# A change to a kernel

A Trainium2 kernel in raw Bass for eight cores. Each change is traced through the code before it is run; then its result is given, and at the end why.

## The kernel

This version passes the check below. Parts that the changes do not touch are left out, as marked.

~~~python
import concourse.bass as bass
from concourse import mybir
from contextlib import ExitStack
F32 = mybir.dt.float32
F32R = mybir.dt.float32r
U8 = mybir.dt.uint8
I32 = mybir.dt.int32
ALU = mybir.AluOpType
ACT = mybir.ActivationFunctionType
AX = mybir.AxisListType
CORES = 8
P = 128
SEQS, SEQ, D, DC = 64 // CORES, 64, 128, 96
TILES = SEQS * SEQ // P
COLS = TILES * P
GROUPS = 2
TG = TILES // GROUPS
GC = TG * P
EPS = 1e-5
A0, F0, A1, F1, A2, F2, A3, F3 = PHASES = range(8)
ATTENTION = (A0, A1, A2, A3)
# ... lines 22 to 26 left out
PAIRS2 = HEADS2 // 2
KEYS3 = 2 * SEQ
MASKED = 1e30
EXPERTS = {F0: 32, F1: 8, F2: 8, F3: 4}
TOP = {F0: 6, F1: 2, F2: 2, F3: 2}
SHARED = {F0: 1, F1: 2, F2: 1}
# ... lines 33 to 39 stand in the diff
Q3 = E3 * HID3 // P
ROUTER_AT = {F0: slice(0, 32), F1: slice(32, 40), F2: slice(40, 48), F3: slice(48, 52)}
# ... lines 42 to 46 left out
PIECES = {F0: 4, F1: 3, F2: 2}
START = {(A0, 0): 0, (A0, 1): 12, (A1, 0): 33, (A1, 1): 50, (A2, 0): 68.3, (A2, 1): 86.5, (A3, 0): 98, (A3, 1): 115.4,
         (F0, 0): 10.5, (F0, 1): 27, (F1, 0): 45, (F1, 1): 62, (F2, 0): 79, (F2, 1): 97.2, (F3, 0): 113, (F3, 1): 128}
LOOP = {(F0, 0): 13.2, (F0, 1): 30.3, (F1, 0): 47.6, (F1, 1): 65.8, (F2, 0): 86.3, (F2, 1): 103.4}
CONTEXT, EARLY = 23, -11
class Signal:
    def __init__(self, sem, counts):
        self.sem, self.counts, self.start = sem, counts, {}
# ... lines 55 to 59 left out
    def value(self, p, g, n):
        return self.start[p, g] + n
    def ended(self, p, g):
        return self.start[p, g] + self.counts[p]
class Steps:
    def __init__(self, signal, p, g, n=0):
        self.sem, self.counted, self.p, self.g, self.n = signal.sem, signal, p, g, n
# ... lines 67 to 69 left out
    def value(self):
        return self.counted.value(self.p, self.g, self.n)
    def ended(self):
        assert self.n == self.counted.counts[self.p], (self.p, self.n)
class Once:
    def __init__(self, sem):
        self.sem, self.n = sem, 0
# ... lines 77 to 79 left out
    def value(self):
        return self.n
def in_turn(*programs):
    at = [[next(program), i] for i, program in enumerate(programs)]
# ... lines 84 to 89 left out
def build(nc, A, out):
    with ExitStack() as ctx:
        K = allocate(nc, ctx, A, out)
        block = ctx.enter_context(nc.Block())
        @block.sync
        def _(sp):
            sync_program(nc, sp, K)
        @block.gpsimd
        def _(pool):
            pool_program(nc, pool, K)
        @block.scalar
        def _(act):
            scalar_program(nc, act, K)
        @block.vector
        def _(dve):
            vector_program(nc, dve, K)
        @block.tensor
        def _(pe):
            tensor_program(nc, pe, K)
class Kernel:
    pass
LN_STEPS = {p: 2 * TG + 1 for p in PHASES} | {F3: 2 * TG + 4}
# ... lines 112 to 117 stand in the diff
    def sb(name, shape, dt=F32):
        return ctx.enter_context(nc.sbuf_tensor(name, shape, dt))
    def signal(name, counts):
        return Signal(ctx.enter_context(nc.semaphore(name)), counts)
    def once(name):
        return ctx.enter_context(nc.semaphore(name))
    def per(n, *phases):
        return {p: n for p in phases}
    K.ln = {}
    for name, phases in (("attention", ATTENTION), ("expert", EXPERT)):
        L = Kernel()
        L.steps = signal(f"{name}_ln_steps", {p: LN_STEPS[p] for p in phases})
        L.factors = signal(f"{name}_factors", per(1, *phases) | ({F3: 2} if F3 in phases else {}))
        L.y_ready = signal(f"{name}_y_ready", per(1, *phases))
        L.yT_psum = signal(f"{name}_yT_psum", per(1, *phases))
        L.yT_ready = signal(f"{name}_yT_ready", per(1, *phases))
        L.x_done = signal(f"{name}_x_done", per(TG, *ATTENTION) if A0 in phases else per(1, F0, F1, F2) | {F3: TG})
        L.yt = sb(f"{name}_yt", [P, TG, D])
        L.stats = sb(f"{name}_stats", [P, TG, 6])
        L.mv = sb(f"{name}_mv", [P, TG, 2])
        L.rstd = sb(f"{name}_rstd", [P, 4, TG])
        for p in phases:
            K.ln[p] = L
    K.yT_a = sb("yT_attention", [P, GC])
    K.yT_f = [sb(f"yT_expert_{i}", [P, GC]) for i in range(2)]
    K.q_psum = signal("q_psum", {A0: 1, A1: 1, A2: 2})
    K.q_ready = signal("q_ready", {A0: 1, A1: 1, A2: 2})
    K.kbd_ready = signal("kbd_ready", per(TG, A0, A1))
    K.s_psum = signal("s_psum", per(TG, *ATTENTION))
    K.max_steps = signal("max_steps", {A0: TG, A1: 2 * TG, A2: TG, A3: 2 * TG})
    K.shift_ready = signal("shift_ready", per(TG, *ATTENTION))
    K.probs_ready = signal("probs_ready", per(TG, *ATTENTION))
    K.pT_psum = signal("pT_psum", per(TG, *ATTENTION))
    K.pT_ready = signal("pT_ready", per(TG, *ATTENTION))
    K.av_psum = signal("av_psum", per(TG, *ATTENTION))
    K.sum_steps = signal("sum_steps", per(TG, *ATTENTION))
    K.out_ready = signal("out_ready", per(TG, *ATTENTION))
    K.oT_psum = signal("oT_psum", per(TG, A1, A2, A3))
    K.oT_ready = signal("oT_ready", per(TG, A1, A2, A3))
    K.proj_psum = signal("proj_psum", per(TG, A1, A2, A3))
    K.bias_added = signal("bias_added", per(1, *ATTENTION) | {F3: 1})
    K.qkv_psum = signal("qkv_psum", {A3: TG})
    K.qk_raw = signal("qk_raw", {A3: TG})
    K.squares = signal("squares", {A3: TG})
    K.vlat_ready = signal("vlat_ready", {A3: TG})
    K.rms_steps = signal("rms_steps", {A3: 2 * TG})
    K.rms_ready = signal("rms_ready", {A3: TG})
    K.qk_normed = signal("qk_normed", {A3: TG})
    K.qkT_psum = signal("qkT_psum", {A3: 2})
    K.qkT_ready = signal("qkT_ready", {A3: 2})
    K.gu_psum = signal("gu_psum", CHUNKS | {F3: 2 * TG})
    K.th_ready = signal("th_ready", CHUNKS)
    K.gate_made = signal("gate_made", CHUNKS)
# ... lines 171 to 178 stand in the diff
    K.logits_psum = signal("logits_psum", per(1, *EXPERT))
    K.logits_ready = signal("logits_ready", {F0: 1})
# ... lines 181 to 187 stand in the diff
    K.var_steps = signal("var_steps", {F3: TG})
    K.rinv_ready = signal("rinv_ready", {F3: TG})
    K.z_ready = signal("z_ready", {F3: TG})
    K.zT_psum = signal("zT_psum", {F3: Q3})
    K.mix_steps = signal("mix_steps", {F3: E3})
    K.onorm_steps = signal("onorm_steps", {F3: 2 * TG + 2})
    K.onorm_factors = signal("onorm_factors", {F3: 1})
    K.ctx_loaded = once("ctx_loaded")
    K.ctxT_loaded = once("ctxT_loaded")
    K.x_loaded = once("x_loaded")
    K.columns_loaded = once("columns_loaded")
    K.rows_loaded = once("rows_loaded")
    K.first_c_loaded = once("first_c_loaded")
    K.first_loaded = once("first_loaded")
    K.router_loaded = once("router_loaded")
    K.w_c_loaded = once("w_c_loaded")
    K.w_x_loaded = once("w_x_loaded")
    K.mask_loaded = once("mask_loaded")
    K.experts_loaded = {p: once(f"experts_loaded_{p}") for p in EXPERTS}
    K.stored = once("stored")
    K.ctx_steps = once("ctx_steps")
    K.ctx_factors = once("ctx_factors")
    K.ctxn_ready = once("ctxn_ready")
    K.cT_psum = once("cT_psum")
    K.cT_ready = once("cT_ready")
    K.const_steps = once("const_steps")
    K.padded = once("padded")
    K.gates_ready = once("gates_ready")
    K.rows_scaled = once("rows_scaled")
    K.fill = once("fill")
    K.sel_ready = once("sel_ready")
    K.sel_steps = once("sel_steps")
    K.maskbias = once("maskbias")
    K.k_psum, K.k_ready = once("k_psum"), once("k_ready")
    K.v_psum, K.v_ready = once("v_psum"), once("v_ready")
    K.k2_psum, K.k2_ready = once("k2_psum"), once("k2_ready")
    K.v2_psum, K.v2_ready = once("v2_psum"), once("v2_ready")
    K.k3_psum, K.k3_raw = once("k3_psum"), once("k3_raw")
    K.k3_steps, K.k3_factors, K.k3_normed = once("k3_steps"), once("k3_factors"), once("k3_normed")
    K.k3T_psum, K.k3_ready = once("k3T_psum"), once("k3_ready")
    K.v3_psum, K.v3_ready = once("v3_psum"), once("v3_ready")
    K.w3_steps = once("w3_steps")
    K.bias3_psum = once("bias3_psum")
    K.bias3_steps = once("bias3_steps")
    K.X = sb("X", [P, TILES, D])
    K.mask_words = sb("mask_words", [P, TILES, SEQ // 4], I32)
    K.mask = K.mask_words[:, :, :].bitcast(U8)
    K.ident = sb("ident", [P, P])
    K.cols = sb("cols", [P, N_COLUMNS])
    K.rows = sb("rows", [P, N_ROWS])
    K.router = sb("router", [P, 52])
    K.logit_bias3 = sb("logit_bias3", [P, E3])
    K.w_first = sb("w_first", [P, D])
    K.w_first_c = sb("w_first_c", [P, 2 * D])
    K.w_x = sb("w_x", [P, 14 * D])
    K.w_c = sb("w_c", [P, 12 * D])
    K.ctx = sb("ctx", [P, TILES, DC])
    K.ctxn = sb("ctxn", [P, TILES, DC])
    K.cT = {A0: sb("cT_first", [P, COLS]), A1: sb("ctxT", [P, COLS]), A3: sb("cT_last", [P, COLS])}
    K.cT[A2] = K.cT[A1]
    K.cstats = sb("cstats", [P, TILES, 6])
    K.cmv = sb("cmv", [P, TILES, 2])
    K.crstd = sb("crstd", [P, 2, TILES])
    K.minus_half = sb("minus_half", [P, 32])
    K.first_act = sb("first_act", [P, 1])
# ... lines 253 to 262 stand in the diff
    K.vd = {p: K.vd_small[:, i, :].rearrange("p (t y j x) -> p t y j x", t=TILES, y=2, j=HP)
            for i, p in enumerate((A0, A1))}
    K.k2 = sb("k2", [P, PAIRS2, COLS])
    K.vd[A2] = sb("vd2", [P, TILES, 2, PAIRS2, DH2 + 1])
# ... lines 267 to 270 left out
    raw1 = sb("raw1", [P, CHUNKS[F1] * 3 * P])
    at = CHUNKS[F2] * 3 * P
    K.raw = {F0: raw[:, :], F1: raw1[:, :], F2: raw[:, 0:at]}
    K.w1 = raw[:, at:at + E3 * HID3].rearrange("p (e h) -> p e h", e=E3)
# ... lines 275 to 281 stand in the diff
    at = len(COLUMNS)
    K.ln3_g, K.ln3_b = K.cols[:, at:at + Q3], K.cols[:, at + Q3:at + 2 * Q3]
    K.row = {n: K.rows[:, i * D:(i + 1) * D] for i, n in enumerate(ROWS)}
    K.bias_row = {A0: K.row["v_b"], A1: K.row["bo1"], A2: K.row["bo2"], A3: K.row["bo3"], F3: K.row["on_b"]}
# ... lines 286 to 303 left out
    def take(self, place, *shape):
        n = 1
        for x in shape:
            n *= x
        at = self.at.get(id(place), 0)
        self.at[id(place)] = at + n
        v = place[:, at:at + n]
        assert v.shape[1] == n, (at, n)
        names = " ".join("abcde"[:len(shape)])
        if len(shape) > 1:
            v = v.rearrange(f"p ({names}) -> p {names}", **{n: x for n, x in zip("abcde", shape)})
        return v
def carve(K, p):
# ... lines 317 to 335 left out
    if p == A3:
# ... lines 337 to 349 left out
        V.outT = V.take(a, GC)
        V.max = V.take(a, 2, 2)
        V.rsum = V.take(a, 2, 2)
# ... lines 353 to 359 stand in the diff
    if p == F3:
        b = K.raw1
        V.z = V.take(b, TG, E3 * HID3)
        V.hid = [V.take(b, GC) for _ in range(4)]
# ... lines 364 to 370 left out
def half(x):
    return slice(SEQ * x, SEQ * (x + 1))
# ... lines 373 to 376 left out
def previous(p, g, among):
    order = [(q, h) for q in among for h in range(GROUPS)]
    i = order.index((p, g))
    return order[i - 1] if i else None
def sync_program(nc, sp, K):
    A = K.A
    def load(dst, name, sem):
        sp.dma_start(dst, A[name]).then_inc(sem, 16)
    def load_experts(p):
        J, n = CHUNKS[p], PIECES[p]
        for i in range(n):
            lo, hi = (x * J // n * 3 * P for x in (i, i + 1))
            sp.dma_start(K.raw[p][:, lo:hi], A[f"experts_{p}"][:, lo:hi]).then_inc(K.experts_loaded[p], 16)
# ... lines 390 to 394 left out
    sp.dma_start(K.rows[:, :], A["rows"].to_broadcast([P, N_ROWS])).then_inc(K.rows_loaded, 16)
# ... lines 396 to 400 left out
    mask = A["mask"].rearrange("(t b) k -> b t k", b=2)
    for x in range(2):
# ... lines 403 to 412 stand in the diff
        for i, t in enumerate(tiles(g)):
            sp.wait_ge(done.sem, done.value(F3, g, i + 1))
# ... lines 415 to 420 stand in the diff
    else:
        done = K.ln[p - 1].x_done
        engine.wait_ge(done.sem, done.ended(p - 1, g))
def normed_vector(nc, dve, K, p, g):
# ... lines 425 to 440 left out
    dve.tensor_scalar(L.rstd[:, 0, :], L.mv[:, :, 1], a, b, ALU.mult, ALU.add).then_inc(steps.sem, steps.one())
# ... lines 442 to 474 left out
def turn_rows(nc, K, bank, source):
    for i in range(TG):
        last = nc.tensor.transpose(bank[:, i * P:(i + 1) * P], source[:, i, :], K.ident[:, :])
    return last
def yT_evacuate(nc, act, K, p, g, out, bank):
    L = K.ln[p]
    act.wait_ge(L.yT_psum.sem, L.yT_psum.value(p, g, 1))
    scale, bias = {A0: ("ln_g", "ln_b"), A3: ("ln_l_g", "ln_l_b")}.get(p, (None, None))
    if scale:
        act.activation(out, bank[:, 0:GC], ACT.Identity, scale=K.col[scale], bias=K.col[bias])\
            .then_inc(L.yT_ready.sem, 1)
    else:
        act.activation(out, bank[:, 0:GC], ACT.Copy).then_inc(L.yT_ready.sem, 1)
def residual(nc, dve, K, p, g, i, t, src):
# ... lines 489 to 491 left out
    dve.scalar_tensor_tensor(out=K.X[:, t, :], in0=src, scalar=K.gates[:, p // 2:p // 2 + 1], in1=K.X[:, t, :],
                             op0=ALU.mult, op1=ALU.add).then_inc(L.x_done.sem, 1)
def attention_banks_free(pe, K, p, g):
    before = previous(p, g, ATTENTION)
# ... lines 496 to 501 stand in the diff
    W, mm, i = K.w[p], nc.tensor.matmul, ATTENTION.index(p)
    k_bank, v_bank = ((1, 2), (3, 0))[i]
    if p == A0:
# ... lines 505 to 513 left out
        pe.wait_ge(K.cT_ready, 1)
# ... lines 515 to 519 left out
    mm(K.bank[k_bank], W["k"], K.cT[p][:, :], start=True, stop=True).then_inc(K.k_psum, 1)
# ... lines 521 to 557 left out
def keys_spread_pool(nc, pool, K, p, g, i):
# ... lines 559 to 562 left out
    before = previous(p, g, (A0, A1))
# ... lines 564 to 569 left out
S_SMALL = ((CA, CB), (CA, CB))
PT_SMALL = ((CC, CD), (CA, CB))
O_SMALL, OT_SMALL = (CC, CA), (CD, CB)
def small_tensor(nc, pe, K, p, g):
    V, W, L, at = K.v[p], K.w[p], K.ln[p], START[p, g]
    bank, mm = K.bank, nc.tensor.matmul
    def scores(i):
# ... lines 577 to 579 left out
        banks = S_SMALL[i]
# ... lines 581 to 602 left out
    def output_turned(i):
        pe.wait_ge(K.out_ready.sem, K.out_ready.value(p, g, i + 1))
        nc.tensor.transpose(bank[OT_SMALL[i]][:, 0:P], V.out[:, i, :], K.ident[:, :]).then_inc(K.oT_psum.sem, 1)
    def project(i):
        pe.wait_ge(K.oT_ready.sem, K.oT_ready.value(p, g, i + 1))
        mm(bank[OT_SMALL[i]][:, P:2 * P], V.outT[:, i * P:(i + 1) * P], W["o"], start=True, stop=True)\
            .then_inc(K.proj_psum.sem, 1)
# ... lines 610 to 615 stand in the diff
    if p == A0:
        pe.wait_ge(K.first_loaded, 16)
# ... lines 618 to 623 stand in the diff
    scores(0)
# ... lines 625 to 629 left out
    if g == 0:
        pe.wait_ge(K.v_ready, ATTENTION.index(p) + 1)
# ... lines 632 to 681 left out
def small_vector(nc, dve, K, p, g):
# ... lines 683 to 730 left out
    yield at + 10.1
# ... lines 732 to 757 stand in the diff
        act.activation(K.k2[:, j, :], K.bank[banks[j]], ACT.Copy).then_inc(K.k2_ready, 1)
    for t in range(TILES):
# ... lines 760 to 766 stand in the diff
def l2_tensor(nc, pe, K, g):
    p = A2
    V, W, L, at = K.v[p], K.w[p], K.ln[p], START[p, g]
    bank, mm = K.bank, nc.tensor.matmul
# ... lines 771 to 815 left out
    turn_rows(nc, K, bank[CC], L.yt).then_inc(L.yT_psum.sem, 1)
# ... lines 817 to 819 left out
    yield at + 2.7
# ... lines 821 to 826 stand in the diff
    yield at + 5.9
    turned(0)
    yield at + 6.8
    if g == 0:
        pe.wait_ge(K.v2_ready, TILES)
# ... lines 832 to 918 left out
def l3_context_tensor(nc, pe, K):
    W, mm, c, at = K.w[A3], nc.tensor.matmul, K.cT[A3], CONTEXT + 8
# ... lines 921 to 955 stand in the diff
    yield at - 6
    dve.wait_ge(K.mask_loaded, 32)
    dve.wait_ge(K.fill, FILLED)
    dve.tensor_scalar(K.mb[:, :, 0:SEQ], K.mask, 1.0, MASKED, ALU.subtract, ALU.mult).then_inc(K.maskbias, 1)
    yield at + 1.5
    dve.wait_ge(K.k3_raw, 2)
    dve.tensor_reduce(V.kss, V.ksq.rearrange("p t (h d) -> p (t h) d", h=2), axis=AX.X, op=ALU.add).then_inc(K.k3_steps, 1)
# ... lines 963 to 966 left out
    dve.tensor_tensor(V.knormed.rearrange("p t (h d) -> p (t h) d", h=2), V.kraw.rearrange("p t (h d) -> p (t h) d", h=2),
                      V.krms.unsqueeze(2).to_broadcast([P, 2 * TILES, DH2]), ALU.mult).then_inc(K.k3_normed, 1)
# ... lines 969 to 976 left out
def l3_tensor(nc, pe, K, g):
    p = A3
    V, W, L, at = K.v[p], K.w[p], K.ln[p], START[p, g]
    bank, mm = K.bank, nc.tensor.matmul
# ... lines 981 to 1019 left out
    turn_rows(nc, K, bank[CC], L.yt).then_inc(L.yT_psum.sem, 1)
    yield at + 2.4
    pe.wait_ge(L.yT_ready.sem, L.yT_ready.value(p, g, 1))
    projected(0)
    yield at + 2.9
# ... lines 1025 to 1030 stand in the diff
        last.then_inc(K.qkT_psum.sem, 1)
    yield at + 7.0
# ... lines 1033 to 1035 left out
    if g == 0:
        pe.wait_ge(K.k3_ready, 1)
# ... lines 1038 to 1059 left out
def l3_scalar(nc, act, K, g):
# ... lines 1061 to 1091 left out
    act.activation(K.k3[:, own(g), :, 1, :], bank[CD][:, 0:GC].rearrange("p (t y k) -> p t y k", t=TG, y=2), ACT.Copy,
                   scale=K.col["kn_g"]).then_inc(K.qkT_ready.sem, 1)
# ... lines 1094 to 1111 left out
def l3_vector(nc, dve, K, g):
# ... lines 1113 to 1162 left out
        yield at + 10.4 + 0.7 * i
        outputs(i)
# ... lines 1165 to 1170 stand in the diff
def weight(K, p, j, which):
    return K.raw[p][:, (j * 3 + which) * P:(j * 3 + which + 1) * P]
def turn(p, g):
# ... lines 1174 to 1187 stand in the diff
        engine.wait_ge(signal.sem, signal.ended(*before))
def chunk_before(p, g, j, n):
    order = [(q, h, i) for q in CHUNKS for h in range(GROUPS) for i in range(CHUNKS[q])]
    at = chunk_number(p, g, j) - n
# ... lines 1192 to 1228 stand in the diff
    for j in range(CHUNKS[p]):
# ... lines 1230 to 1236 stand in the diff
        if p == F2 and j >= SHARED[p]:
# ... lines 1238 to 1244 stand in the diff
    V, L, J, SH = K.v[p], K.ln[p], CHUNKS[p], SHARED[p]
    d_bank = K.bank[D_BANK]
    for j in range(J):
# ... lines 1248 to 1250 left out
        if p == F2 or j < SH:
            pe.wait_ge(K.prod_made.sem, K.prod_made.value(p, g, j + 1))
        else:
            pe.wait_ge(K.hid_made.sem, K.hid_made.value(p, g, j - SH + 1))
        nc.tensor.matmul(d_bank[:, 0:GC], weight(K, p, j, 2), V.prod[chunk_number(p, g, j) % PRODS],
                         start=j == 0, stop=j == J - 1).then_inc(K.down_done.sem, 1)
    yield down_at(p, g, J - 1) + 0.9
    pe.wait_ge(K.dt_ready.sem, K.dt_ready.value(p, g, 1))
    for i in range(TG):
        last = nc.tensor.transpose(d_bank[:, i * P:(i + 1) * P], V.dt[:, i * P:(i + 1) * P], K.ident[:, :])
# ... lines 1261 to 1286 stand in the diff
    V, J = K.v[p], CHUNKS[p]
    for j in range(J):
# ... lines 1289 to 1295 stand in the diff
        .then_inc(K.dt_ready.sem, 1)
def experts_pool(nc, pool, K, p, g):
    V, SH = K.v[p], SHARED[p]
    yT = K.yT_f[turn(p, g) % 2]
    for j in range(SH, CHUNKS[p]):
        r = expert_of(p, j)
        if p == F2:
# ... lines 1303 to 1305 left out
            pool.wait_ge(K.c_ready.sem, K.c_ready.value(p, g, r // 2 + 1))
            if r >= YCS:
                pool.wait_ge(K.gu_psum.sem, K.gu_psum.value(p, g, j - YCS + 1))
            elif g:
                pool.wait_ge(K.gu_psum.sem, K.gu_psum.ended(p, 0))
            pool.tensor_tensor(V.yc[r % YCS], yT[:, :], V.c[:, r, :], ALU.mult).then_inc(K.yc_made.sem, 1)
# ... lines 1312 to 1328 stand in the diff
        before = chunk_before(p, g, j, PRODS)
        if before:
            dve.wait_ge(K.down_done.sem, K.down_done.value(before[0], before[1], before[2] + 1))
        dve.scalar_tensor_tensor(out=V.prod[n % PRODS], in0=V.gate[n % 2], scalar=0.5, in1=bank[:, GC:2 * GC],
                                 op0=ALU.mult, op1=ALU.mult).then_inc(K.prod_made.sem, 1)
# ... lines 1334 to 1336 left out
    dve.tensor_tensor(x, K.bank[D_BANK][:, 0:GC], x, ALU.add).then_inc(L.x_done.sem, 1)
R1_STEPS = {F1: 5, F2: 3, F3: 4}
ROUTE_PARTS = {F0: 8, F1: 3, F2: 1, F3: 1}
def route_views(K, p):
    R = Kernel()
    E = 32 if p == F0 else 8
    R.E, at = E, 0
    tile = K.route
    def take(*shape):
        nonlocal at
        n = 1
        for x in shape:
            n *= x
        v = tile[:, at:at + n]
        at += n
        assert at <= tile.shape[1]
        if len(shape) > 1:
            v = v.rearrange("p (a b) -> p a b", a=shape[0])
        return v
    resets = {32: take(TG, 32), 8: take(TG, 8)}
    R.resets = resets
    R.equal, R.rank = take(TG, 32), take(TG, 32)
    R.score, R.biased, R.masked = take(TG, E), take(TG, E), take(TG, E)
    if p == F3:
        R.score = K.score3[:, :, :]
    R.best, R.tmp, R.d, R.e, R.sel, R.cw = (take(TG, n) for n in (8, E, E, E, E, E))
    R.group, R.gsel = take(TG, 8), take(TG, 8)
    R.n, R.sum, R.inv = take(TG, 1), take(TG, 1), take(TG, 1)
    R.touch = take(TG, 1)
    return R
# ... lines 1367 to 1394 left out
def route_first(nc, dve, K, p, g, steps, bank):
    R = route_views(K, p)
    if p == F0:
        return
    dve.wait_ge(K.logits_psum.sem, K.logits_psum.value(p, g, 1))
    n = EXPERTS[p]
    lg = bank[:, 0:TG * n].rearrange("p (t e) -> p t e", t=TG)
    if p == F1:
        dve.tensor_tensor(R.score, lg, K.ebias1.unsqueeze(1).to_broadcast([P, TG, 8]), ALU.add).then_inc(steps.sem, steps.one())
        best8(nc, dve, R, steps, R.score)
        dve.tensor_tensor(R.d, R.score, R.best[:, :, 0:1].to_broadcast([P, TG, 8]), ALU.subtract).then_inc(steps.sem, steps.one())
    elif p == F2:
        dve.tensor_copy(R.score, lg).then_inc(steps.sem, steps.one())
        dve.wait_ge(steps.sem, steps.value())
        dve.tensor_reduce(R.sum, R.score, axis=AX.X, op=ALU.max).then_inc(steps.sem, steps.one())
        dve.wait_ge(steps.sem, steps.value())
        dve.tensor_tensor(R.d, R.score, R.sum.to_broadcast([P, TG, 8]), ALU.subtract).then_inc(steps.sem, steps.one())
    else:
        L = K.ln[F3]
        dve.wait_ge(L.factors.sem, L.factors.value(p, g, 2))
        r2 = L.rstd[:, 3, :].unsqueeze(2)
        dve.tensor_tensor(R.tmp[:, :, 0:4], lg, r2.to_broadcast([P, TG, 4]), ALU.mult).then_inc(steps.sem, steps.one())
        dve.wait_ge(steps.sem, steps.value())
        dve.tensor_tensor(R.score[:, :, 0:4], R.tmp[:, :, 0:4], K.logit_bias3[:, :].unsqueeze(1).to_broadcast([P, TG, 4]),
                          ALU.add).then_inc(steps.sem, steps.one())
        dve.wait_ge(steps.sem, steps.value())
        dve.tensor_reduce(R.sum, R.score, axis=AX.X, op=ALU.max).then_inc(steps.sem, steps.one())
        dve.wait_ge(steps.sem, steps.value())
        dve.tensor_tensor(R.d, R.score, R.sum.to_broadcast([P, TG, 8]), ALU.subtract).then_inc(steps.sem, steps.one())
    assert steps.n == R1_STEPS[p]
def route_second(nc, dve, K, p, g, steps, part):
    R = route_views(K, p)
    E, k = R.E, TOP[p]
# ... lines 1428 to 1473 left out
    elif p == F1:
        dve.wait_ge(K.exp_ready.sem, K.exp_ready.value(p, g, 1))
        dve.tensor_tensor(R.tmp, R.e, R.sel, ALU.mult).then_inc(steps.sem, steps.one())
        dve.wait_ge(steps.sem, steps.value())
        over_sum(R.cw, R.tmp, 0.0, 1.0)
    else:
# ... lines 1480 to 1485 left out
        if p == F2:
            dve.tensor_tensor(R.cw, R.masked, R.sel, ALU.mult).then_inc(steps.sem, steps.one())
        else:
            dve.tensor_tensor(R.biased, R.masked, R.sel, ALU.mult).then_inc(steps.sem, steps.one())
            dve.wait_ge(steps.sem, steps.value())
            over_sum(K.v[p].cw, R.biased, 1e-8, 1.0)
    if part == ROUTE_PARTS[p] - 1:
        steps.ended()
# ... lines 1494 to 1515 stand in the diff
def hidden3(K, i, e):
    return K.bank[H3_BANKS[i][e // 2]][:, (e % 2) * HID3:(e % 2 + 1) * HID3]
def l3_experts_tensor(nc, pe, K, g):
    p = F3
    V, L, at, yT = K.v[p], K.ln[p], START[p, g], K.yT_f[turn(p, g) % 2]
    mm, bank = nc.tensor.matmul, K.bank
# ... lines 1522 to 1525 left out
    if g == 0:
        yield at + 0.5
        pe.wait_ge(K.c_ready.sem, K.c_ready.ended(F2, 1))
        pe.wait_ge(K.w3_steps, W3_PREPARED)
        mm(bank[R_BANK][:, 0:E3], K.rn_b[:, :], K.rcol[F3], start=True, stop=True).then_inc(K.bias3_psum, 1)
    yield at + 1.8
    if g:
        pe.wait_ge(L.x_done.sem, L.x_done.ended(F3, 0))
# ... lines 1534 to 1691 left out
def constants_pool(nc, pool, K):
# ... lines 1693 to 1722 left out
    pool.memset(K.mb[:, :, SEQ:KEYS3], 0.0).then_inc(K.fill, 1)
# ... lines 1724 to 1732 left out
    last.then_inc(K.sel_steps, 1)
# ... lines 1734 to 1743 stand in the diff
    dve.wait_ge(K.ctx_loaded, 16)
# ... lines 1745 to 1750 left out
    dve.tensor_scalar(K.crstd[:, 0, :], K.cmv[:, :, 1], 1.0, EPS, ALU.mult, ALU.add).then_inc(steps.sem, steps.one())
# ... lines 1752 to 1757 left out
def padded_vector(nc, dve, K):
# ... lines 1759 to 1762 left out
    dve.memset(K.vd_small[:, :, :], 0.0).then_inc(K.fill, 1)
# ... lines 1764 to 1771 stand in the diff
    for p in ATTENTION:
        row = K.bias_row[p]
        dve.tensor_scalar(row, row, K.gates[:, p // 2:p // 2 + 1], None, ALU.mult)
    out = K.rows[:, 4 * D:6 * D]
    dve.tensor_scalar(out, out, K.gates[:, 7:8], None, ALU.mult).then_inc(K.rows_scaled, 1)
def gates_scalar(nc, act, K):
# ... lines 1778 to 1782 left out
    act.activation(K.gates, K.gates, ACT.Tanh).then_inc(K.gates_ready, 1)
def pool_program(nc, pool, K):
    E, G = (F0, F1, F2), range(GROUPS)
# ... lines 1786 to 1790 left out
def scalar_program(nc, act, K):
    E, G = (F0, F1, F2), range(GROUPS)
# ... lines 1793 to 1798 left out
def vector_program(nc, dve, K):
    E, G = (F0, F1, F2), range(GROUPS)
# ... lines 1801 to 1808 left out
def tensor_program(nc, pe, K):
    E, G = (F0, F1, F2), range(GROUPS)
# ... lines 1811 to 1879 left out
~~~

## The check

Each version is built for the chip and then run in the instruction-level simulator with its race detector on. The run must end, and the outputs must be finite and agree with the reference within bounds. A version can fail by a data race, a semaphore race, a deadlock, NaN or inf, wrong values, a read of memory that it has not written, or a refusal by the build. The simulator fills memory that was never written with NaN and refuses most reads of bytes that still belong to an earlier tile. The race detector takes semaphore waits and drains, with what follows from them, as order. Queue order serves between TensorE's matmuls and transposes, except in the row-tile case below; on another engine it does not order a compute instruction's write after an earlier compute instruction's read, whatever the distance. It also counts as data races, when nothing orders them, two engines on one PSUM bank and 32-partition quadrant, reads included; two matmuls from different row tiles of one tiling mode into one bank and quadrant; and two Pool instructions in which different Q7 cores both read or both write the same 16 partitions, the cores being counted from each operand's start partition. A wait on an engine's compute instruction covers its earlier compute instructions. Most reads of SBUF or PSUM bytes last written under another tensor's name are refused, padding included.

## Change 1, to the kernel above

~~~diff
--- before.py
+++ after.py
@@ -33,7 +33,8 @@
 CHUNKS = {F0: 17, F1: 18, F2: 9}
 ROUTED = {p: CHUNKS[p] - SHARED[p] for p in CHUNKS}
 SPREADS = {F0: 16, F1: 8, F2: 8}
-PRODS = 8
+PRODS = 14
+SPREAD_PIECES = {F0: 4, F1: 2}
 YCS = 3
 HID3 = 256
 E3 = EXPERTS[F3]
@@ -112,6 +113,7 @@
 ROUTE_STEPS = {F0: 33 - 4, F1: 18 - 2, F2: 19 - 2, F3: 24 - 2}
 CA, CB, CC, CD = 4, 5, 6, 7
 D_BANK, R_BANK = 2, 3
+FRONT_BANK = CD
 def allocate(nc, ctx, A, out):
     K = Kernel()
     K.A, K.out = A, out
@@ -171,8 +173,11 @@
     K.prod_made = signal("prod_made", CHUNKS)
     K.hid_made = signal("hid_made", {F0: ROUTED[F0], F1: ROUTED[F1]})
     K.yc_made = signal("yc_made", {F2: ROUTED[F2]})
-    K.c_psum = signal("c_psum", {p: SPREADS[p] // 2 for p in CHUNKS})
-    K.c_ready = signal("c_ready", {p: SPREADS[p] // 2 for p in CHUNKS})
+    K.c_psum = signal("c_psum", {F2: SPREADS[F2] // 2})
+    K.c_ready = signal("c_ready", {F2: SPREADS[F2] // 2})
+    K.c_stored = signal("c_stored", per(16, F0, F1))
+    K.c_loaded = {p: [[once(f"c_loaded_{p}_{g}_{i}") for i in range(SPREAD_PIECES[p])] for g in range(GROUPS)]
+                  for p in SPREAD_PIECES}
     K.down_done = signal("down_done", CHUNKS | {F3: E3})
     K.dt_ready = signal("dt_ready", per(1, *CHUNKS))
     K.outT_psum = signal("outT_psum", per(1, *CHUNKS))
@@ -181,7 +186,7 @@
     K.exp_ready = signal("exp_ready", per(1, F1, F2, F3))
     K.route_steps = signal("route_steps", ROUTE_STEPS)
     K.cw_psum = signal("cw_psum", per(1, *CHUNKS))
-    K.cw_steps = signal("cw_steps", per(1, *CHUNKS))
+    K.cw_steps = signal("cw_steps", per(1, F2))
     K.cwT_ready = signal("cwT_ready", per(1, *CHUNKS))
     K.hid_ready = signal("hid_ready", {F3: Q3})
     K.sq_ready = signal("sq_ready", {F3: TG})
@@ -253,10 +258,11 @@
     K.route = sb("route", [P, 900])
     K.score3 = sb("score3", [P, TG, 8])
     K.rn_b, K.wmean = sb("rn_b", [P, P]), sb("wmean", [P, E3])
-    K.sel = {F0: sb("sel_pairs", [P, 16, P], F32R), F1: sb("sel_ones", [P, 8, P], F32R)}
-    K.sel[F2] = K.sel[F1]
-    K.cwT = {F0: sb("cwT_32", [P, GC], F32R), F1: sb("cwT_8", [P, GC], F32R)}
-    K.cwT[F2] = K.cwT[F1]
+    K.sel = sb("sel_ones", [P, 8, P], F32R)
+    K.cwT = sb("cwT", [P, GC], F32R)
+    K.cw_rows = sb("cw_rows", [32, GC])
+    K.scratch = {p: nc.dram_tensor(f"c_scratch_{p}", (GROUPS, EXPERTS[p], GC), F32, kind="Internal").ap()
+                 for p in SPREAD_PIECES}
     K.diag = sb("diag", [P, HP])
     K.kT = {p: sb(f"kT_{p}", [P, TILES, 2, SEQ]) for p in (A0, A1)}
     K.vd_small = sb("vd_small", [P, 2, TILES * 2 * HP * 2 * (DH + 1)])
@@ -275,7 +281,7 @@
     K.w2 = raw[:, at + E3 * HID3:at + 2 * E3 * HID3].rearrange("p (c d) -> p c d", c=Q3)
     K.raw1 = raw1
     K.attn = sb("attn", [P, 7200])
-    K.work = sb("work", [P, 8192])
+    K.work = sb("work", [P, 39 * GC])
     K.ps = ctx.enter_context(nc.psum_tensor("ps", [P, 8, 512], F32))
     K.bank = [K.ps[:, i, :] for i in range(8)]
     K.col = {n: K.cols[:, i:i + 1] for i, n in enumerate(COLUMNS)}
@@ -353,7 +359,7 @@
     if p in CHUNKS:
         V.c = V.take(w, 16, GC)
         V.prod = [V.take(w, GC) for _ in range(PRODS)]
-        V.th = [V.take(w, GC) for _ in range(2)]
+        V.th = [V.take(w, GC) for _ in range(3)]
         V.gate = [V.take(w, GC) for _ in range(2)]
         V.yc = [V.take(w, GC) for _ in range(YCS)]
         V.dt = V.take(w, GC)
@@ -403,10 +409,14 @@
         sp.dma_start(K.mask_words[half(x), :, :], mask[x:x + 1].to_broadcast([SEQ, TILES, SEQ // 4]))\
             .then_inc(K.mask_loaded, 16)
     load_experts(F1)
+    spread_weights(nc, sp, K, F0, 0)
+    spread_weights(nc, sp, K, F0, 1)
+    spread_weights(nc, sp, K, F1, 0)
     sp.wait_ge(K.down_done.sem, K.down_done.ended(F0, 1))
     load_experts(F2)
     load(K.w1, "experts_up_3", K.experts_loaded[F3])
     load(K.w2, "experts_down_3", K.experts_loaded[F3])
+    spread_weights(nc, sp, K, F1, 1)
     out_v = K.out.rearrange("(t b) s d -> (b s) t d", b=2)
     done = K.ln[F3].x_done
     for g in range(GROUPS):
@@ -415,6 +425,23 @@
             sp.dma_start(out_v[:, t, :], K.X[:, t, :]).then_inc(K.stored, 16)
     sp.wait_ge(K.mask_loaded, 32)
     sp.wait_ge(K.stored, 16 * TILES)
+def spread_weights(nc, sp, K, p, g):
+    V, E, n = K.v[p], EXPERTS[p], SPREAD_PIECES[p]
+    sp.wait_ge(K.cwT_ready.sem, K.cwT_ready.value(p, g, 1))
+    sp.dma_start(K.scratch[p][g], K.cw_rows[0:E, :]).then_inc(K.c_stored.sem, 16)
+    before = previous(p, g, (F0, F1))
+    if before:
+        sp.wait_ge(K.hid_made.sem, K.hid_made.ended(*before))
+    sp.wait_ge(K.c_stored.sem, K.c_stored.ended(p, g))
+    m = 2 if p == F0 else 1
+    rows = K.scratch[p][g].rearrange("(r m) q -> m r q", m=m)
+    each = SPREADS[p] // n
+    for i in range(n):
+        for x in range(m):
+            part = half(x) if m == 2 else slice(0, P)
+            sp.dma_start(V.c[part, i * each:(i + 1) * each, :],
+                         rows[x:x + 1, i * each:(i + 1) * each, :].to_broadcast([P // m, each, GC]))\
+                .then_inc(K.c_loaded[p][g][i], 16)
 def x_ready(engine, K, p, g):
     if p == A0:
         engine.wait_ge(K.x_loaded, 16)
@@ -496,6 +523,15 @@
     if before:
         done = K.ln[A0].x_done
         pe.wait_ge(done.sem, done.ended(*before))
+def front_finished(pe, K, p, g):
+    before = previous(p, g, ATTENTION)
+    if before is None or p == A3 and g == 1:
+        return
+    q, h = (before[0] + 1, before[1])
+    if q == F0:
+        pe.wait_ge(K.logits_ready.sem, K.logits_ready.value(q, h, 1))
+    else:
+        pe.wait_ge(K.route_steps.sem, K.route_steps.value(q, h, 1))
 def tiled_first(nc, K, bank, stationary, moving):
     nc.tensor.matmul(bank[:, 0:8], stationary, moving, start=True, stop=True)
 def small_context_tensor(nc, pe, K, p, at):
@@ -610,6 +646,8 @@
     early = (p, g) == (A0, 0)
     yield EARLY + 5.5 if early else at + 1.8
     attention_banks_free(pe, K, p, g)
+    if (p, g) == (A1, 0):
+        pe.wait_ge(K.k3_ready, 1)
     pe.wait_ge(L.y_ready.sem, L.y_ready.value(p, g, 1))
     turn_rows(nc, K, bank[CC], L.yt).then_inc(L.yT_psum.sem, 1)
     yield EARLY + 6.6 if early else at + 2.4
@@ -618,6 +656,7 @@
     else:
         pe.wait_ge(K.w_x_loaded, 16)
     pe.wait_ge(L.yT_ready.sem, L.yT_ready.value(p, g, 1))
+    front_finished(pe, K, p, g)
     mm(bank[CD][:, 0:GC], W["q"], K.yT_a[:, :], start=True, stop=True).then_inc(K.q_psum.sem, 1)
     yield at + 3.1
     pe.wait_ge(K.q_ready.sem, K.q_ready.value(p, g, 1))
@@ -732,26 +771,34 @@
     outputs(1)
     yield at + (10.4 if p == A0 else 11.6)
     added(1)
+CONTEXT_BANKS = (CA, CB, CC, CA, CB, CC, CA, CB)
 def l2_context_tensor(nc, pe, K):
     W, mm, c = K.w[A2], nc.tensor.matmul, K.cT[A2]
-    banks = (CA, CB, CC, CD)
+    banks = CONTEXT_BANKS
     for j in range(PAIRS2):
         yield CONTEXT + j
         if j == 0:
             attention_banks_free(pe, K, A1, 0)
+        if j >= 3:
+            pe.wait_ge(K.k2_ready, j - 2)
         mm(K.bank[banks[j]], W["k"][:, j * P:(j + 1) * P], c[:, :], start=True, stop=True).then_inc(K.k2_psum, 1)
     w = W["v"].rearrange("c (j h d) -> c j h d", j=PAIRS2, h=2)
     n = PAIRS2 * DH2
     for t in range(TILES):
         yield CONTEXT + PAIRS2 + t
-        pe.wait_ge(K.k2_ready, t + 1)
+        if t == 0:
+            pe.wait_ge(K.k2_ready, 2)
+        elif t <= 2:
+            pe.wait_ge(K.k2_ready, t + 2)
+        if t == 3:
+            pe.wait_ge(K.v2_ready, 1)
         for y in range(2):
             for h in range(2):
-                last = mm(K.bank[banks[t]][half(h), y * n:(y + 1) * n], c[:, t * P + y * SEQ:t * P + (y + 1) * SEQ],
+                last = mm(K.bank[banks[PAIRS2 + t]][half(h), y * n:(y + 1) * n], c[:, t * P + y * SEQ:t * P + (y + 1) * SEQ],
                           w[:, :, h, :], start=True, stop=True)
         last.then_inc(K.v2_psum, 1)
 def l2_context_scalar(nc, act, K):
-    banks = (CA, CB, CC, CD)
+    banks = CONTEXT_BANKS
     for j in range(PAIRS2):
         yield CONTEXT + j + 0.6
         act.wait_ge(K.k2_psum, j + 1)
@@ -760,7 +807,7 @@
         yield CONTEXT + PAIRS2 + t + 0.6
         act.wait_ge(K.v2_psum, t + 1)
         act.activation(K.vd[A2][:, t, :, :, 0:DH2],
-                       K.bank[banks[t]].rearrange("p (y j d) -> p y j d", y=2, j=PAIRS2), ACT.Copy).then_inc(K.v2_ready, 1)
+                       K.bank[banks[PAIRS2 + t]].rearrange("p (y j d) -> p y j d", y=2, j=PAIRS2), ACT.Copy).then_inc(K.v2_ready, 1)
 S_L2 = ((CC, CD), (CA, CB))
 PT_L2, O_L2 = (CC, CA), ((CC, CD), (CA, CB))
 OT_L2, PROJ_L2 = (CC, CA), (CD, CB)
@@ -821,6 +868,7 @@
     queries(1)
     yield at + 3.7
     pe.wait_ge(K.q_ready.sem, K.q_ready.value(p, g, 2))
+    front_finished(pe, K, p, g)
     scores(0)
     yield at + 4.4
     scores(1)
@@ -921,35 +969,35 @@
     yield at
     pe.wait_ge(K.v2_ready, TILES)
     for t in range(TILES):
-        last = mm(K.bank[CA][:, t * D:(t + 1) * D], c[:, t * P:(t + 1) * P], W["kc"], start=True, stop=True)
+        last = mm(K.bank[CC][:, t * D:(t + 1) * D], c[:, t * P:(t + 1) * P], W["kc"], start=True, stop=True)
     last.then_inc(K.k3_psum, 1)
     yield at + 0.5
     for t in range(TILES):
         for y in range(2):
             n = (2 * t + y) % 4
-            last = mm(K.bank[(CC, CD)[t // 2]][half(0), n * D:(n + 1) * D], c[:, t * P + y * SEQ:t * P + (y + 1) * SEQ],
+            last = mm(K.bank[(CA, CB)[t // 2]][half(0), n * D:(n + 1) * D], c[:, t * P + y * SEQ:t * P + (y + 1) * SEQ],
                       W["vc"], start=True, stop=True)
     last.then_inc(K.v3_psum, 1)
     yield at + 4
     pe.wait_ge(K.k3_normed, 1)
     for t in range(TILES):
-        last = nc.tensor.transpose(K.bank[CB][:, t * P:(t + 1) * P], K.v[A3].knormed[:, t, :], K.ident[:, :])
+        last = nc.tensor.transpose(K.bank[CC][:, t * P:(t + 1) * P], K.v[A3].knormed[:, t, :], K.ident[:, :])
     last.then_inc(K.k3T_psum, 1)
 def l3_context_scalar(nc, act, K):
     V, at = K.v[A3], CONTEXT + 8
     yield at + 0.5
     act.wait_ge(K.k3_psum, 1)
-    act.activation(V.kraw.rearrange("p t d -> p (t d)"), K.bank[CA], ACT.Copy).then_inc(K.k3_raw, 1)
+    act.activation(V.kraw.rearrange("p t d -> p (t d)"), K.bank[CC], ACT.Copy).then_inc(K.k3_raw, 1)
     yield at + 0.6
-    act.activation(V.ksq.rearrange("p t d -> p (t d)"), K.bank[CA], ACT.Square).then_inc(K.k3_raw, 1)
+    act.activation(V.ksq.rearrange("p t d -> p (t d)"), K.bank[CC], ACT.Square).then_inc(K.k3_raw, 1)
     yield at + 1.5
     act.wait_ge(K.v3_psum, 1)
     act.activation(K.vd[A3][half(0), :, :, :, 0:DH2].rearrange("p t y h d -> p (t y) h d"),
-                   K.ps[half(0), CC:CD + 1, :].rearrange("p b (n h d) -> p (b n) h d", n=4, h=2), ACT.Copy)\
+                   K.ps[half(0), CA:CB + 1, :].rearrange("p b (n h d) -> p (b n) h d", n=4, h=2), ACT.Copy)\
         .then_inc(K.v3_ready, 1)
     yield at + 4.6
     act.wait_ge(K.k3T_psum, 1)
-    act.activation(K.k3[:, :, :, 0, :], K.bank[CB].rearrange("p (t y k) -> p t y k", t=TILES, y=2), ACT.Copy,
+    act.activation(K.k3[:, :, :, 0, :], K.bank[CC].rearrange("p (t y k) -> p t y k", t=TILES, y=2), ACT.Copy,
                    scale=K.col["kn_g"]).then_inc(K.k3_ready, 1)
 def l3_context_vector(nc, dve, K):
     V, at = K.v[A3], CONTEXT + 8
@@ -1025,6 +1073,7 @@
     projected(1)
     yield at + 6.0
     pe.wait_ge(K.qk_normed.sem, K.qk_normed.value(p, g, TG))
+    front_finished(pe, K, p, g)
     for x in range(2):
         for i in range(TG):
             last = nc.tensor.transpose(bank[(CC, CD)[x]][:, i * P:(i + 1) * P], V.normed[:, x, i, :], K.ident[:, :])
@@ -1165,6 +1214,11 @@
     for i in range(TG):
         yield at + 11.6 + 0.6 * i
         added(i)
+CW_BANK = {F0: D_BANK, F1: D_BANK, F2: R_BANK}
+UP_BANKS = (0, 1, 3)
+def up_bank(p, g, j):
+    n = chunk_number(p, g, j)
+    return UP_BANKS[n % 3] if p != F2 else n % 2
 def expert_of(p, j):
     r = j - SHARED[p]
     return r // 2 if p == F1 else r
@@ -1174,14 +1228,18 @@
     return EXPERT.index(p) * GROUPS + g
 def chunk_number(p, g, j):
     return sum(CHUNKS[q] for q in CHUNKS for _ in range(GROUPS) if q < p) + g * CHUNKS[p] + j
+DOWN_FROM = 9.5
 def down_at(p, g, j):
     L, J = LOOP[p, g], CHUNKS[p]
     if p == F2:
         return L + j + 2.4
-    return L + 7.2 + j * (J - 5.9) / (J - 1)
+    return L + DOWN_FROM + j * (J + 1.3 - DOWN_FROM) / (J - 1)
 def spread_at(p, g, r):
-    first, each = {F0: (5.0, 0.35), F1: (4.5, 0.6), F2: (-0.6, 0.5)}[p]
-    return LOOP[p, g] + first + each * r
+    if p == F2:
+        return LOOP[p, g] - 0.6 + 0.5 * r
+    tail = previous(p, g, tuple(CHUNKS))
+    late = LOOP[tail] + CHUNKS[tail[0]] + 3.0 if tail else 0.0
+    return max(START[p, g] + (7.0 if p == F0 else 5.6), late)
 def experts_free(engine, signal, p, g):
     before = previous(p, g, tuple(q for q in EXPERT if q in signal.counts))
     if before:
@@ -1192,37 +1250,40 @@
     return order[at] if at >= 0 else None
 def experts_front_tensor(nc, pe, K, p, g):
     L, at, yT = K.ln[p], START[p, g], K.yT_f[turn(p, g) % 2]
-    r_bank, mm, E = K.bank[R_BANK], nc.tensor.matmul, EXPERTS[p]
+    front, mm, E = K.bank[FRONT_BANK], nc.tensor.matmul, EXPERTS[p]
     yield at + 1.8
-    if p == F0 and g == 0:
-        pe.wait_ge(K.k_ready, 2)
-        pe.wait_ge(K.v_ready, 2)
-        pe.wait_ge(K.cT_ready, 2)
-    experts_free(pe, K.c_ready, p, g)
     pe.wait_ge(L.y_ready.sem, L.y_ready.value(p, g, 1))
-    turn_rows(nc, K, r_bank, L.yt).then_inc(L.yT_psum.sem, 1)
+    turn_rows(nc, K, front, L.yt).then_inc(L.yT_psum.sem, 1)
     yield at + 2.4
     pe.wait_ge(K.router_loaded, 16)
     pe.wait_ge(L.yT_ready.sem, L.yT_ready.value(p, g, 1))
     for i in range(TG):
-        last = mm(r_bank[:, i * E:(i + 1) * E], yT[:, i * P:(i + 1) * P], K.rcol[p], start=True, stop=True)
+        last = mm(front[:, i * E:(i + 1) * E], yT[:, i * P:(i + 1) * P], K.rcol[p], start=True, stop=True)
     last.then_inc(K.logits_psum.sem, 1)
     yield spread_at(p, g, 0) - 0.8
+    if p == F2:
+        if g == 0:
+            pe.wait_ge(K.prod_made.sem, K.prod_made.ended(F1, 1))
+        else:
+            pe.wait_ge(K.c_ready.sem, K.c_ready.ended(F2, 0))
+    else:
+        experts_free(pe, L.x_done, p, g)
     pe.wait_ge(K.route_steps.sem, K.route_steps.ended(p, g))
-    cw = route_views(K, p).cw
+    cw, bank = route_views(K, p).cw, K.bank[CW_BANK[p]]
     for i in range(TG):
-        last = nc.tensor.transpose(r_bank[0:cw.shape[2], i * P:(i + 1) * P], cw[:, i, :], K.ident[:, :])
+        last = nc.tensor.transpose(bank[0:cw.shape[2], i * P:(i + 1) * P], cw[:, i, :], K.ident[:, :])
     last.then_inc(K.cw_psum.sem, 1)
-    if p == F0 and g == 0:
-        pe.wait_ge(K.sel_ready, 2)
+    if p != F2:
+        return
     for k in range(SPREADS[p] // 2):
         yield spread_at(p, g, 2 * k)
         if k == 0:
+            pe.wait_ge(K.sel_ready, 1)
             pe.wait_ge(K.cwT_ready.sem, K.cwT_ready.value(p, g, 1))
         else:
             pe.wait_ge(K.c_ready.sem, K.c_ready.value(p, g, k))
         for x in range(2):
-            last = mm(r_bank[:, x * GC:(x + 1) * GC], K.sel[p][:, 2 * k + x, :], K.cwT[p][:, :], start=True, stop=True)
+            last = mm(bank[:, x * GC:(x + 1) * GC], K.sel[:, 2 * k + x, :], K.cwT[:, :], start=True, stop=True)
         last.then_inc(K.c_psum.sem, 1)
 def experts_up_tensor(nc, pe, K, p, g):
     V, yT, mm = K.v[p], K.yT_f[turn(p, g) % 2], nc.tensor.matmul
@@ -1230,7 +1291,13 @@
         yield LOOP[p, g] + j
         if j == 0:
             pe.wait_ge(K.experts_loaded[p], 16 * PIECES[p])
-        before = chunk_before(p, g, j, 2)
+        before = chunk_before(p, g, j, 2 if p == F2 else 3)
+        if (p, g) == (F2, 0) and j < 2:
+            before = (F1, 1, CHUNKS[F1] - 1)
+        if p == F0 and g == 0 and j == 0:
+            pe.wait_ge(K.k_ready, 2)
+            pe.wait_ge(K.v_ready, 2)
+            pe.wait_ge(K.cT_ready, 2)
         if before:
             pe.wait_ge(K.prod_made.sem, K.prod_made.value(before[0], before[1], before[2] + 1))
         moving = yT[:, :]
@@ -1238,7 +1305,7 @@
             r = j - SHARED[p]
             pe.wait_ge(K.yc_made.sem, K.yc_made.value(p, g, r + 1))
             moving = V.yc[r % YCS]
-        bank = K.bank[chunk_number(p, g, j) % 2]
+        bank = K.bank[up_bank(p, g, j)]
         mm(bank[:, 0:GC], weight(K, p, j, 0), moving, start=True, stop=True)
         mm(bank[:, GC:2 * GC], weight(K, p, j, 1), moving, start=True, stop=True).then_inc(K.gu_psum.sem, 1)
 def experts_down_tensor(nc, pe, K, p, g):
@@ -1261,26 +1328,26 @@
     last.then_inc(K.outT_psum.sem, 1)
 def experts_front_scalar(nc, act, K, p, g):
     L, V, at = K.ln[p], K.v[p], START[p, g]
-    r_bank = K.bank[R_BANK]
+    front = K.bank[FRONT_BANK]
     yield at + 2.1
-    yT_evacuate(nc, act, K, p, g, K.yT_f[turn(p, g) % 2][:, :], r_bank)
+    yT_evacuate(nc, act, K, p, g, K.yT_f[turn(p, g) % 2][:, :], front)
     R = route_views(K, p)
     yield at + 2.8
     if p == F0:
         act.wait_ge(K.logits_psum.sem, K.logits_psum.value(p, g, 1))
-        act.activation(R.score, r_bank[:, 0:TG * 32].rearrange("p (t e) -> p t e", t=TG), ACT.Tanh,
+        act.activation(R.score, front[:, 0:TG * 32].rearrange("p (t e) -> p t e", t=TG), ACT.Tanh,
                        scale=0.5).then_inc(K.logits_ready.sem, 1)
     else:
         act.wait_ge(K.route_steps.sem, K.route_steps.value(p, g, R1_STEPS[p]))
         act.activation(R.e, R.d, ACT.Exp).then_inc(K.exp_ready.sem, 1)
+    if p != F2:
+        return
     for k in range(SPREADS[p] // 2):
         yield spread_at(p, g, 2 * k) + 0.3
         act.wait_ge(K.c_psum.sem, K.c_psum.value(p, g, k + 1))
         if k == 0:
-            before = previous(p, g, tuple(CHUNKS))
-            if before:
-                used = K.yc_made if before[0] == F2 else K.hid_made
-                act.wait_ge(used.sem, used.ended(*before))
+            used = K.yc_made if g else K.hid_made
+            act.wait_ge(used.sem, used.ended(*previous(p, g, tuple(CHUNKS))))
         act.activation(V.c[:, 2 * k:2 * k + 2, :], K.bank[R_BANK].rearrange("p (r q) -> p r q", r=2), ACT.Copy)\
             .then_inc(K.c_ready.sem, 1)
 def experts_scalar(nc, act, K, p, g):
@@ -1289,7 +1356,7 @@
         n = chunk_number(p, g, j)
         yield LOOP[p, g] + j + 0.6
         act.wait_ge(K.gu_psum.sem, K.gu_psum.value(p, g, j + 1))
-        act.activation(V.th[n % 2], K.bank[n % 2][:, 0:GC], ACT.Tanh, scale=0.5).then_inc(K.th_ready.sem, 1)
+        act.activation(V.th[n % 3], K.bank[up_bank(p, g, j)][:, 0:GC], ACT.Tanh, scale=0.5).then_inc(K.th_ready.sem, 1)
     yield down_at(p, g, J - 1) + 0.5
     act.wait_ge(K.down_done.sem, K.down_done.value(p, g, J))
     act.activation(V.dt, K.bank[D_BANK][:, 0:GC], ACT.Copy, scale=K.gates[:, 4 + p // 2:5 + p // 2])\
@@ -1312,17 +1379,19 @@
             continue
         yield down_at(p, g, j) - 0.8
         pool.wait_ge(K.prod_made.sem, K.prod_made.value(p, g, j + 1))
-        pool.wait_ge(K.c_ready.sem, K.c_ready.value(p, g, r // 2 + 1))
+        piece, fresh = divmod(r, SPREADS[p] // SPREAD_PIECES[p])
+        if fresh == 0 and (p == F0 or (j - SH) % 2 == 0):
+            pool.wait_ge(K.c_loaded[p][g][piece], 32 if p == F0 else 16)
         prod = V.prod[chunk_number(p, g, j) % PRODS]
         pool.tensor_tensor(prod, prod, V.c[:, r, :], ALU.mult).then_inc(K.hid_made.sem, 1)
 def experts_vector(nc, dve, K, p, g):
     V, L, J = K.v[p], K.ln[p], CHUNKS[p]
     for j in range(J):
         n = chunk_number(p, g, j)
-        bank = K.bank[n % 2]
+        bank = K.bank[up_bank(p, g, j)]
         yield LOOP[p, g] + j + 0.9
         dve.wait_ge(K.th_ready.sem, K.th_ready.value(p, g, j + 1))
-        dve.scalar_tensor_tensor(out=V.gate[n % 2], in0=V.th[n % 2], scalar=1.0, in1=bank[:, 0:GC], op0=ALU.add,
+        dve.scalar_tensor_tensor(out=V.gate[n % 2], in0=V.th[n % 3], scalar=1.0, in1=bank[:, 0:GC], op0=ALU.add,
                                  op1=ALU.mult).then_inc(K.gate_made.sem, 1)
         yield LOOP[p, g] + j + 1.05
         dve.wait_ge(K.gate_made.sem, K.gate_made.value(p, g, j + 1))
@@ -1494,22 +1563,25 @@
 def experts_front_vector(nc, dve, K, p, g):
     at = START[p, g]
     steps = Steps(K.route_steps, p, g)
-    r_bank = K.bank[R_BANK]
     if p != F0:
         yield at + 2.7
-        route_first(nc, dve, K, p, g, steps, r_bank)
-    parts = ROUTE_PARTS[p]
-    over = spread_at(p, g, 0) - 1.0 - (at + 2.9)
+        route_first(nc, dve, K, p, g, steps, K.bank[FRONT_BANK])
+    parts, over = ROUTE_PARTS[p], {F0: 3.2, F1: 2.0, F2: 0.0}[p]
     for part in range(parts):
         yield at + 2.9 + over * part / parts
         route_second(nc, dve, K, p, g, steps, part)
     yield spread_at(p, g, 0) - 0.5
-    E = 32 if p == F0 else 8
-    cwT = K.cwT[p]
+    E, bank = EXPERTS[p], K.bank[CW_BANK[p]]
     dve.wait_ge(K.cw_psum.sem, K.cw_psum.value(p, g, 1))
-    dve.tensor_copy(cwT[0:E, :], r_bank[0:E, 0:GC]).then_inc(K.cw_steps.sem, 1)
+    if p != F2:
+        before = previous(p, g, (F0, F1))
+        if before:
+            dve.wait_ge(K.c_stored.sem, K.c_stored.ended(*before))
+        dve.tensor_copy(K.cw_rows[0:E, :], bank[0:E, 0:GC]).then_inc(K.cwT_ready.sem, 1)
+        return
+    dve.tensor_copy(K.cwT[0:E, :], bank[0:E, 0:GC]).then_inc(K.cw_steps.sem, 1)
     dve.wait_ge(K.cw_steps.sem, K.cw_steps.value(p, g, 1))
-    dve.tensor_tensor(cwT[32:32 + E, :], r_bank[0:E, 0:GC], cwT[0:E, :].bitcast(F32), ALU.subtract)\
+    dve.tensor_tensor(K.cwT[32:32 + E, :], bank[0:E, 0:GC], K.cwT[0:E, :].bitcast(F32), ALU.subtract)\
         .then_inc(K.cwT_ready.sem, 1)
 H3_BANKS, T3_BANKS, D3_BANKS = ((0, 1), (D_BANK, R_BANK)), (1, D_BANK), (R_BANK, 0)
 W3_PREPARED = 4
@@ -1734,10 +1806,8 @@
 def selectors_vector(nc, dve, K):
     yield 6.8
     dve.wait_ge(K.const_steps, 3)
-    for p, n in ((F0, 32), (F1, 8)):
-        out = K.sel[p][:, :, :].rearrange("p a m -> p (a m)").rearrange("p (e i) -> p e i", e=n)
-        high, low = (K.ident[:, x:x + n].unsqueeze(2).to_broadcast([P, n, out.shape[2]]) for x in (0, 32))
-        dve.tensor_tensor(out, high, low, ALU.add).then_inc(K.sel_ready, 1)
+    high, low = (K.ident[:, x:x + 8].unsqueeze(2).to_broadcast([P, 8, P]) for x in (0, 32))
+    dve.tensor_tensor(K.sel[:, :, :], high, low, ALU.add).then_inc(K.sel_ready, 1)
 def context_normed_vector(nc, dve, K):
     steps = Once(K.ctx_steps)
     yield -12
@@ -1764,8 +1834,7 @@
     yield -3
     for tile in (K.cT[A1], K.cT[A3], K.w_c):
         dve.memset(tile[DC:P, :], 0.0).then_inc(K.padded, 1)
-    for p in (F1, F0):
-        dve.memset(K.cwT[p][:, :].bitcast(F32), 0.0)
+    dve.memset(K.cwT[:, :].bitcast(F32), 0.0)
 def rows_scaled_vector(nc, dve, K):
     yield 3.5
     dve.wait_ge(K.gates_ready, 2)
~~~

### Trace

1. Hunks in order:
 - PRODS becomes 14 and SPREAD_PIECES is added. FRONT_BANK=CD.
 - c_psum/c_ready now cover F2 only. c_stored, c_loaded, cw_rows and DRAM scratch are new.
 - sel and cwT shrink to one each. work is 39*GC, and th has 3 slots.
 - SP gains spread_weights.
 - front_finished and a k3_ready wait are added on PE.
 - The L2 context moves to banks CA, CB, CC, and the L3 context swaps CA/CB/CC.
 - CW_BANK, up_bank (0,1,3), DOWN_FROM and spread_at are new or changed.
 - The cw transposes of F0/F1 wait for x_done. Pool waits for c_loaded. DVE writes cw_rows.
 - The selectors and the padding memset are reduced.

2. Space. TILES=4, TG=2, GC=256. work takes c 16 + prod 14 + th 3 + gate 2 + yc 3 + dt 1 = 39 slots, which equals 39*GC. Bytes per partition: work +7168, sel_pairs -8192, one cwT -1024, cw_rows +1024. The net is -1024, so space closes.

3. Do the spread DMAs carry the right rows? F0 has E=32, m=2, r=16, each=4. Half 0 gets expert 2r and half 1 gets 2r+1, which matches the removed selector view (32 experts of 64 columns). There are two DMAs per piece, so 32, and Pool waits for 32. F1 has m=1, each=4, so 16. Each piece has its own semaphore, so no mixed counts occur. The DRAM read follows `sp.wait_ge(K.c_stored.sem, K.c_stored.ended(p, g))`.

4. Are V.c and cw_rows overwritten early? SP waits `hid_made.ended(*before)` before the loads. DVE waits `c_stored.ended(*before)` before rewriting cw_rows. For F2, ACT waits hid_made of (F1,1), then yc_made. All are ordered.

5. Up banks. F0/F1 use n%3 over (0,1,3) and wait for prod_made three chunks back. th[n%3] is reused by ACT three chunks on; PE's wait for prod_made n-3 before gu_psum n carries DVE's read of th. F2 starts at n=70, so its banks are 0,1, after prod_made of (F1,1) chunk 17. R_BANK for (F2,0) cw also waits for `prod_made.ended(F1, 1)`. This closes.

6. L2 context banks are CA,CB,CC,CA | CB,CC,CA,CB. Trip j=3 (CA) waits k2_ready 1. t=0 (CB) waits 2, t=1 (CC) waits 3, t=2 (CA) waits 4, t=3 (CB) waits v2_ready 1. Each matches the last reader of its bank.

7. L3 context. k3T transposes are emitted on PE after `yield at + 4` with at=CONTEXT+8=31, so at 35. The new wait in small_tensor for (A1,0) is after `yield at + 1.8`, with START 33, so at 34.8: `pe.wait_ge(K.k3_ready, 1)`. k3_ready is incremented by ACT only after k3T_psum, which needs the PE transposes at 35. Is the wait therefore in front of its own producer? If the two are separate programs merged by time, yes: 34.8 < 35 and PE stalls for ever. The list given to in_turn in tensor_program is left out. If both generators were chained in one program the order would be forced the other way. This is a strong deadlock suspicion, not fully settled.

8. The cw transposes share D_BANK with down/outT. In experts_front_tensor, at spread_at-0.8, PE runs `experts_free(pe, L.x_done, p, g)`. x_done of the earlier group comes from DVE adding `K.bank[D_BANK][:, 0:GC]`, the output of the transposes PE emits at down_at(J-1)+0.9. So those transposes must come first in the PE program.
 - (F0,1): spread = max(27+7, 13.2+17+3=33.2) = 34, cw at 33.2. outT of (F0,0) at 13.2+18.3+0.9 = 32.4. In order.
 - (F1,0): spread = max(50.6, 50.3), cw at 49.8. outT of (F0,1) at 30.3+18.3+0.9 = 49.5. In order.
 - (F1,1): spread = max(67.6, 47.6+18+3=68.6), cw at 67.8. outT of (F1,0) at 47.6+19.3+0.9 = 67.8. A nominal tie.

9. The tie in doubles, counted in units of 2^-47 (grid 2 above 64).
 - cw: 47.6 = 6699104445713613. Plus 18 gives ...109517, rounded to even 9232379236109516. Plus 3 gives 9654591701175500. Minus 0.8 gives ...491237.6, rounded to 9542001710491238.
 - outT: 47.6+9.5 = 8036110585089229. (18+1.3-9.5) = 1379227385882214.5. Times 17 and divided by 17 it returns the same. The sum ...971443.5 rounds to 9415337970971444. Plus 0.9 gives ...491239.2, rounded to 9542001710491240.
 
 The cw step (…238) sorts before outT (…240).

10. Consequence at (F1,1). PE reaches the wait for x_done of (F1,0) with the outT transposes of (F1,0) behind it in its queue. DVE's residual add needs those transposes, so x_done never comes. PE, DVE, ACT and SP then stop. Even with exact equality, the index of the generators would decide, and that is left out. DVE's cw copy at 68.1 also waits for cw_psum; the time of the residual add is in left-out lines.

11. Do the remaining front_finished waits close? (A0,1) needs logits_ready of (F0,0). The PE logits are at 10.5+2.4=12.9, before 14.4. (A1,0) at 35.4 needs the logits of (F0,1) at 29.4. These are in order.

12. Weighing. The data paths, space and ring depths hold. Two PE waits stand before the instruction that leads to their increment. The k3_ready wait at 34.8 against the transposes at 35 would be met first. The x_done wait at (F1,1) would come later, by rounding of the yield times. Both rest on merging by time, which in_turn suggests. The forecast is that the simulator stops with engines waiting on each other.

Verdict before the run: it deadlocks (chance of passing: 13 in 100).

### Result

The version deadlocked.

~~~text
DeadlockException: Deadlock detected!
simulate(): machine quiescent with 18 timeline(s) still parked — deadlock:
  core 0 I-1283: parked on SemWait { wait: SyncWait { sync_type: semaphore, id: 138, ant_name: Some("th_ready"), wait_mode: sem_ge_imm, wait_value: Some(23), wait_reg: None }, receive_overhead_ns: 7 }
  core 0 I-237: parked on SemWait { wait: SyncWait { sync_type: semaphore, id: 140, ant_name: Some("prod_made"), wait_mode: sem_ge_imm, wait_value: Some(23), wait_reg: None }, receive_overhead_ns: 8 }
  core 0 I-2598: parked on SemWait { wait: SyncWait { sync_type: semaphore, id: 220, ant_name: Some("k3_ready"), wait_mode: sem_ge_imm, wait_value: Some(1), wait_reg: None }, receive_overhead_ns: 12 }
  core 0 I-573: parked on SemWait { wait: SyncWait { sync_type: semaphore, id: 103, ant_name: Some("attention_yT_psum"), wait_mode: sem_ge_imm, wait_value: Some(3), wait_reg: None }, receive_overhead_ns: 8 }
[cut]
~~~

## Trying a fix

Step 7 found it: PE I-2598 waits for `k3_ready` 1. I-573 shows the second leg: `attention_yT_psum` 3 belongs to (A1,0), likely ahead of ACT's key evacuation at 35.6. Both producers must precede 34.8. Step 10's tie at 67.8 is mended too.

~~~diff
--- before.py
+++ after.py
@@ -979,5 +979,5 @@
                       W["vc"], start=True, stop=True)
     last.then_inc(K.v3_psum, 1)
-    yield at + 4
+    yield at + 3.5
     pe.wait_ge(K.k3_normed, 1)
     for t in range(TILES):
@@ -996,5 +996,5 @@
                    K.ps[half(0), CA:CB + 1, :].rearrange("p b (n h d) -> p (b n) h d", n=4, h=2), ACT.Copy)\
         .then_inc(K.v3_ready, 1)
-    yield at + 4.6
+    yield at + 3.7
     act.wait_ge(K.k3T_psum, 1)
     act.activation(K.k3[:, :, :, 0, :], K.bank[CC].rearrange("p (t y k) -> p t y k", t=TILES, y=2), ACT.Copy,
@@ -1239,5 +1239,5 @@
         return LOOP[p, g] - 0.6 + 0.5 * r
     tail = previous(p, g, tuple(CHUNKS))
-    late = LOOP[tail] + CHUNKS[tail[0]] + 3.0 if tail else 0.0
+    late = LOOP[tail] + CHUNKS[tail[0]] + 3.5 if tail else 0.0
     return max(START[p, g] + (7.0 if p == F0 else 5.6), late)
 def experts_free(engine, signal, p, g):
~~~

The `k3T` transposes now stand at 34.5 and their evacuation at 34.7, before PE's wait at 34.8, and bank `CC` stays guarded. For (F1,1) the `cw` transposes move to 68.3 and the copy to 68.6, behind the output transposes at 67.8. The risks are left-out yields of DVE and Pool before `k3_normed`, and a race that the deadlock hid. No count or space changes, so passing is likely. Chance of passing: 77 in 100.

The patched version passed the check.

The run confirms that the three hunks together clear the deadlock; the patched version was not run on a chip. It cures the fault and drops no wait. The cause's "Both producers must precede 34.8" is too strict for ScalarE: its copy has to stand before its own A1 yT wait, whose time the try guessed at. Hunk 3 also moves the cw step of `(F1, 0)` from 49.8 to 50.0. No hunk was tested alone.

## Why change 1 failed

The deciding rule comes from code and message: a queue cannot pass a wait whose increment depends on work behind it. The emission order comes from the `yield` times and is fixed before anything runs. Before the change the printed `small_tensor` had no `k3_ready` wait and the k3 transposes went to bank `CB`, so their place after `turn_rows` closed no cycle. A chip would hang too: the Trainium skill's "Debugging Trainium Hangs" lists unsatisfiable waits as a cause, and its TensorE page limits the reordering to LDWEIGHTS.

The trace in hindsight. The forecast was right. Step 7 decided it. Its comparison of times covered TensorE's queue only and did not reach ScalarE's, where the A1 yT wait also stood before the `k3_ready` copy. Its merge by time rested on the left-out `in_turn` body and list; the parked `k3_ready` wait fits it but does not alone settle that doubt.

Steps 8 to 10 named a second fault. Recounted, the `(F1, 1)` cw wait sorts at …238 and the outT transposes of `(F1, 0)` at …240, in units of 2^-47, so the order is wrong by one rounding step. The run stopped earlier and no run had this fault alone, so it rests on the arithmetic. The patched version does not have it: hunk 3's 3.5 puts the cw wait at about 68.3, after 67.8. Step 10 also left open the time of DVE's residual add, which is not printed.

To carry over. When a wait is added to a program that is merged with others by yield time, see that every instruction on its own queue that leads to the increment stands before it. On each intermediate engine's queue, see that the instruction leading to the increment stands before any wait that depends on work behind the new wait. Where two such times are nominally equal, work out the floating-point order.
